# A change to a kernel

A Trainium2 kernel in raw Bass. Each change is traced through the code before it is run; then its result is given, and at the end why.

## The inputs

From the reference program:

~~~python
kernel_name = 'mk_macaron_d2_jaxref_r8_4e11c7'
~~~

The reference program's inputs, by name, type and shape:

~~~text
L0_attn_hidden_states: float32 [1, 1024, 512]
L0_attn_w_qkv: float32 [768, 512]
L0_attn_b_qkv: float32 [768]
L0_attn_w_dense: float32 [512, 512]
L0_attn_b_dense: float32 [512]
L0_ffn_gate_w: float32 [16, 512]
L0_ffn_bias: float32 [16]
L0_ffn_Wg: float32 [16, 256, 512]
L0_ffn_Wu: float32 [16, 256, 512]
L0_ffn_Wd: float32 [16, 512, 256]
L0_ffn_Sg: float32 [256, 512]
L0_ffn_Su: float32 [256, 512]
L0_ffn_Sd: float32 [512, 256]
L1_attn_Wqkv: float32 [512, 384]
L1_attn_bqkv: float32 [384]
L1_attn_Wo: float32 [128, 512]
L1_attn_bo: float32 [512]
L1_ffn_up: float32 [16, 32, 128]
L1_ffn_down: float32 [16, 128, 32]
L1_ffn_perm: int32 [512]
~~~

## The kernel

This version passes the check below. Parts that the changes do not touch are left out, as marked.

~~~python
from contextlib import ExitStack
import concourse.bass as bass
from concourse import mybir
ALU = mybir.AluOpType
ACT = mybir.ActivationFunctionType
AX = mybir.AxisListType
F32 = mybir.dt.float32
F32R = mybir.dt.float32r
BF16 = mybir.dt.bfloat16
I32 = mybir.dt.int32
U32 = mybir.dt.uint32
P = 128
S = 1024
# ... lines 14 to 228 left out
            before = sb("before", [P, P], BF16)
# ... lines 230 to 877 left out
def butterfly_layer(m, name, out):
# ... lines 879 to 881 left out
    TC = CH // P
# ... lines 883 to 1039 left out
def full_attention_layer(m, name):
# ... lines 1041 to 1043 left out
    with ExitStack() as ctx:
# ... lines 1045 to 1074 left out
        TC = CH // P
# ... lines 1076 to 1261 left out
def causal_attention_layer(m, name, split):
# ... lines 1263 to 1275 left out
    with ExitStack() as outer:
# ... lines 1277 to 1280 left out
        consts, stack_in, ones_done = sem("consts"), sem("stack_in"), sem("ones_done")
# ... lines 1282 to 1296 left out
        with ExitStack() as ctx:
# ... lines 1298 to 1522 left out
            TC = CH // P
# ... lines 1524 to 1537 left out
            mx_done, mx_read, neg_chain, neg_done, neg_turn, neg_read = (
                sem("mx_done"), sem("mx_read"), sem("neg_chain"), sem("neg_done"), sem("neg_turn"), sem("neg_read"))
# ... lines 1540 to 1543 left out
            MAX_UNITS = [(t, kc, h) for c in range(NCH) for t in range((c + 1) * TC - 1, c * TC - 1, -1)
                         for kc in range(c + 1) for h in range(QPK)]
            NMU = len(MAX_UNITS)
            HALF0 = sum(t < TC for t, _, _ in MAX_UNITS)
# ... lines 1548 to 1556 left out
            with nc.Block() as block:
# ... lines 1558 to 1564 left out
                    project_sp(sp)
                    for s in range(NPB):
                        sp.wait_ge(part_out[s], 16 * len(range(s, len(TURN), NPB)))
                    sp.wait_ge(vt_done, 1)
                    sp.dma_start(wd_raw[:, :, :], m.dram["w_dense"][:, 0:KT // 2, :]).then_inc(dense_in, 16)
                    sp.dma_start(b_out[:, :], m.dram["b_dense"].rearrange("(a h) -> a h", a=1).broadcast_to([P, H])).then_inc(dense_in, 16)
                    def put_maxima(gn, h):
                        sp.wait_ge(neg_read, gn * NCH + h + 1)
                        for a in range(MROWS):
                            sp.dma_start(qs[STACK + a:STACK + a + 1, queries(gn):queries(gn) + QG].rearrange(
                                "a (h s) -> a h s", h=QPK)[:, :, h * CH:(h + 1) * CH],
                                neg_turned[h][a * QPK:(a + 1) * QPK, :]).then_inc(neg_in[h], 16)
                    for g in range(KV):
                        if g == 0:
                            load(1)
                            put_maxima(0, 0)
                        put_maxima(g, 1)
                        if g + 2 < KV:
                            load(g + 2)
                        if g == KT // 2:
                            sp.wait_ge(wd_ready, KT // 2)
                            sp.dma_start(wd_raw[:, :, :], m.dram["w_dense"][:, KT // 2:KT, :]).then_inc(dense_in, 16)
                        if g + 1 < KV:
                            put_maxima(g + 1, 0)
                @block.gpsimd
                def _(pool):
                    def split_maxima(gn, h):
                        base = gn * sum(NEG_OPS) + sum(NEG_OPS[:h])
                        k = 0
                        pool.wait_ge(mx_read, gn * NMU + (NMU if h else HALF0))
                        source = top[:, h * TC:(h + 1) * TC, :]
                        nc.gpsimd.tensor_scalar(neg[:, :, :], source, -1.0, None, ALU.mult).then_inc(neg_chain, 1)
                        k += 1
                        pool.wait_ge(neg_chain, base + k)
                        if some(gn * NCH + h - 1):
                            pool.wait_ge(neg_turn, gn * NCH + h - 1)
                        nc.gpsimd.tensor_copy(neg_parts[h][:, :, 0, :], neg[:, :, :]).then_inc(neg_chain, 1)
                        k += 1
                        pool.wait_ge(neg_chain, base + k)
                        nc.gpsimd.tensor_tensor(left[:, :, :], neg[:, :, :], neg_parts[h][:, :, 0, :], ALU.subtract).then_inc(neg_chain, 1)
                        k += 1
                        pool.wait_ge(neg_chain, base + k)
                        nc.gpsimd.tensor_copy(neg_parts[h][:, :, 1, :], left[:, :, :]).then_inc(neg_chain, 1)
                        k += 1
                        pool.wait_ge(neg_chain, base + k)
                        nc.gpsimd.tensor_tensor(neg_parts[h][:, :, 2, :], left[:, :, :], neg_parts[h][:, :, 1, :],
                                                ALU.subtract).then_inc(neg_done, 1)
                    def values(g):
                        pool.wait_ge(pv_done, g * NS + 1)
                        nc.gpsimd.tensor_copy(v_now[:, :, :], v_all[:, :, g:g + 1, :].rearrange(
                            "p t a d -> p t (a d)")).then_inc(v_ready, 1)
                    def mask(g, u):
                        c, kb = STEPS[u]
                        o = kb * P - c * CH
                        pool.wait_ge(exp_done, g * (NS * QPK) + ((u + 1) * QPK + BANKS))
                        nc.gpsimd.affine_select(prob[u % PROBS][:, :, o:o + P], prob[u % PROBS][:, :, o:o + P], [[0, QPK], [1, P]],
                                                ALU.is_ge, 0.0, base=0, channel_multiplier=-1).then_inc(masked, 1)
                    def prepare_dense(g):
                        if g == 0:
                            pool.wait_ge(dense_in, 32)
                        if g == KT // 2:
                            pool.wait_ge(dense_in, 48)
                        if g < KT:
                            raw = wd_raw[:, g % (KT // 2), :]
                            nc.gpsimd.tensor_copy(wd_hi[:, g, :], raw).then_inc(wd_half, 1)
                            pool.wait_ge(wd_half, g + 1)
                            nc.gpsimd.tensor_tensor(wd_lo[:, g, :], raw, wd_hi[:, g, :].bitcast(F32),
                                                    ALU.subtract).then_inc(wd_ready, 1)
                        nc.gpsimd.tensor_tensor(m.x[:, g, :], m.x[:, g, :], b_out[:, :], ALU.add).then_inc(x_biased, 1)
                    def group(g, first, more):
                        if not first:
                            split_maxima(g, 1)
                        for u in range(NS):
                            if u in DIAGONAL:
                                mask(g, u)
                            if u == 0:
                                values(g)
                            if u == C0 - 1 and more:
                                split_maxima(g + 1, 0)
                            if u == C0 + 3:
# ... lines 1645 to 1653 stand in the diff
                    next_rstd(m, pool)
                @block.tensor
                def _(pe):
                    def maximum(gn, i):
                        t, kc, h = MAX_UNITS[i]
                        mu = gn * NMU + i
                        if i == 0:
                            pe.wait_ge(stack_in, (gn + 1) * (16 * LOADS))
                        if some(mu - (BANKS - 1)):
                            pe.wait_ge(mx_read, mu - (BANKS - 1))
                        w = min(CH, (t + 1) * P - kc * CH)
                        at = queries(gn) + h * S + t * P
                        nc.tensor.matmul(mx[i % BANKS][:, 0:w], qs[0:STACK, at:at + P],
                                         ks[0:STACK, gn * S + kc * CH:gn * S + kc * CH + w], start=True, stop=True).then_inc(mx_done, 1)
                    def turn_maxima(gn, h):
                        pe.wait_ge(neg_done, gn * NCH + h + 1)
                        if gn * NCH + h >= 1:
                            pe.wait_ge(neg_read, gn * NCH + h)
                        for u in range(TC):
                            last = nc.tensor.transpose(small[0:MROWS * QPK, u * P:(u + 1) * P],
                                                       neg_parts[h][:, u, :, :].rearrange("p a h -> p (a h)"), ident[:, :])
                        last.then_inc(neg_turn, 1)
                    def scores(g, u, h):
                        c, kb = STEPS[u]
                        pe.wait_ge(exp_done, g * (NS * QPK) + (u * QPK + h + 1))
                        o = max(0, kb * P - c * CH)
                        b = (u * QPK + h) % BANKS
                        at = queries(g) + h * S + c * CH
                        nc.tensor.matmul(sc[b][:, o:CH], ks[0:STACK + MROWS, g * S + kb * P:g * S + (kb + 1) * P],
                                         qs[0:STACK + MROWS, at + o:at + CH],
                                         start=True, stop=True).then_inc(sc_done, 1)
                    def values(g, u):
                        c, kb = STEPS[u]
                        if u in DIAGONAL:
                            pe.wait_ge(masked, g * len(DIAGONAL) + (DIAGONAL.index(u) + 1))
                        else:
                            pe.wait_ge(exp_done, g * (NS * QPK) + ((u + 1) * QPK + BANKS))
                        if u == 0:
                            pe.wait_ge(v_ready, g + 1)
                        if kb == 0:
                            pe.wait_ge(po_read, g * NCH + (c + 1))
                        o = max(0, kb * P - c * CH)
                        for h in range(QPK):
                            last = nc.tensor.matmul(po[2 * HD * h:2 * HD * (h + 1), o:CH], v_now[:, kb, :],
                                                    prob[u % PROBS][:, h, o:CH], start=(kb == 0), stop=(kb == (c + 1) * TC - 1))
                        last.then_inc(pv_done, 1)
                    def turn_output(g, c):
                        pe.wait_ge(po_read, g * NCH + (c + 2))
                        for u in range(TC):
                            last = nc.tensor.transpose(small_f[:, u * P:(u + 1) * P], out_t[:, u * P:(u + 1) * P], m.ident[:, :])
                        last.then_inc(out_turn, 1)
                    def group(g, first, more):
                        for u in range(NS):
                            if u == 0 or u == C0:
                                pe.wait_ge(neg_in[STEPS[u][0]], g * (16 * MROWS) + 16 * MROWS)
                            for h in range(QPK):
                                scores(g, u, h)
                                if more:
                                    maximum(g + 1, UPS * u + h)
                                if h == 2 and u >= 2:
                                    values(g, u - 2)
                                elif h == 2 and not first:
                                    values(g - 1, NS - 2 + u)
                            if u == 1 and not first:
                                pe.wait_ge(ctx_done, g * NCH)
                                turn_maxima(g, 1)
                            if u == 3 and not first:
                                pe.wait_ge(neg_read, g * NCH + 2)
                                turn_output(g - 1, 1)
                            if u == C0 + 1 and more:
                                pe.wait_ge(ctx_done, g * NCH + 1)
                                turn_maxima(g + 1, 0)
                            if u == C0 + 4:
                                if more:
                                    pe.wait_ge(neg_read, g * NCH + NCH + 1)
                                else:
                                    pe.wait_ge(ctx_done, g * NCH + 1)
                                turn_output(g, 0)
                    project_pe(pe)
                    pe.sem_inc(pv_done, 1)
                    pe.sem_inc(out_turn, 1)
                    pe.wait_ge(consts, 1)
# ... lines 1736 to 1742 stand in the diff
                    pe.wait_ge(v_done, NCH)
                    pe.wait_ge(cos_done, len(TURN))
                    def turn_context(t):
                        if t == 0:
                            pe.wait_ge(mx_read, KV * NMU)
                        if t % TC == 0:
                            pe.wait_ge(ctx_done, KV * NCH + t // TC)
                        transpose_tile(m, pe, cm, xd[t % 2], t, ready=False)
                    def dense(t):
                        pe.wait_ge(cm.xt_lo, t + 1)
                        if t == 0:
                            pe.wait_ge(wd_ready, KT)
                        if t == 1:
                            pe.wait_ge(exp_done, KV * NS * QPK + BANKS)
                        if t >= 2:
                            pe.wait_ge(x_done, t - 1)
                        rows = slice(t * P, (t + 1) * P)
                        product(nc, yd[t % 2][:, :], [(m.xt_hi[:, k, rows], m.xt_lo[:, k, rows], wd_hi[:, k, :],
                                                       wd_lo[:, k, :]) for k in range(KT)]).then_inc(y_done, 1)
                    for g in range(KV):
                        group(g, g == 0, g < KV - 1)
                    values(KV - 1, NS - 2)
                    turn_context(0)
                    turn_context(1)
                    values(KV - 1, NS - 1)
                    dense(0)
                    turn_context(2)
                    dense(1)
                    turn_output(KV - 1, 1)
                    turn_context(3)
                    for t in range(2, T):
                        dense(t)
                        if t + 2 < T:
                            turn_context(t + 2)
                @block.scalar
                def _(act):
                    def read_maxima(gn, h):
                        act.wait_ge(neg_turn, gn * NCH + h + 1)
                        if gn:
                            act.wait_ge(neg_in[h], gn * (16 * MROWS))
                        nc.scalar.copy(neg_turned[h][:, :], small[0:MROWS * QPK, 0:CH]).then_inc(neg_read, 1)
                    def read_output(g, c):
                        act.wait_ge(pv_done, g * NS + ((C0, NS)[c] + 1))
                        act.wait_ge(out_turn, g * NCH + (c + 1))
                        nc.scalar.copy(out_t[:, :], po[:, :]).then_inc(po_read, 1)
                    def group(g, first, more):
                        for u in range(NS):
                            c, kb = STEPS[u]
                            o = max(0, kb * P - c * CH)
                            if some(g * NS + u - 1):
                                act.wait_ge(pv_done, g * NS + u - 1)
                            for h in range(QPK):
                                act.wait_ge(sc_done, g * (NS * QPK) + (u * QPK + h + 1))
                                nc.scalar.activation(prob[u % PROBS][:, h, o:CH], sc[(u * QPK + h) % BANKS][:, o:CH], ACT.Exp,
                                                     scale=SCALE).then_inc(exp_done, 1)
                                if u == 2 and h == 0 and not first:
                                    read_maxima(g, 1)
                            if u == 1 and not first:
                                read_output(g - 1, 1)
                            if u == C0 + 1:
                                read_output(g, 0)
                            if u == C0 + 2 and more:
                                read_maxima(g + 1, 0)
                    project_act(act)
                    nc.scalar.activation(warm[:, :], m.ident[0:1, 0:1], ACT.Exp).then_inc(exp_done, BANKS)
                    for h in range(NCH):
                        read_maxima(0, h)
                    for g in range(KV):
                        group(g, g == 0, g < KV - 1)
                    for t in range(T):
                        hi_tile(m, act, cm, xd[t % 2], t)
                        if t == 1:
                            read_output(KV - 1, 1)
                @block.vector
                def _(dve):
                    def maximum(gn, i):
                        t, kc, h = MAX_UNITS[i]
                        w = min(CH, (t + 1) * P - kc * CH)
                        if i == 0 and some(gn):
                            dve.wait_ge(neg_done, gn * NCH - 1)
                        if i == HALF0 and some(gn):
                            dve.wait_ge(neg_done, gn * NCH)
# ... lines 1825 to 1881 left out
        self.both = sb("gather_spread", [P, 2 * KT, H], F32R)
# ... lines 1883 to 2034 left out
~~~

## The check

Each version is built for the chip and then run in the instruction-level simulator with its race detector on. The run must end, and the outputs must be finite and agree with the reference within bounds. A version can fail by a data race, a semaphore race, a deadlock, NaN or inf, wrong values, a read of memory that it has not written, or a refusal by the build. The simulator fills memory that was never written with NaN and refuses most reads of bytes that still belong to an earlier tile. The race detector takes semaphore waits and drains, with what follows from them, as order. Queue order serves between TensorE's matmuls and transposes, except in the row-tile case below; on another engine it does not order a compute instruction's write after an earlier compute instruction's read, whatever the distance. It also counts as data races, when nothing orders them, two engines on one PSUM bank and 32-partition quadrant, reads included; two matmuls from different row tiles of one tiling mode into one bank and quadrant; and two Pool instructions in which different Q7 cores both read or both write the same 16 partitions, the cores being counted from each operand's start partition. A wait on an engine's compute instruction covers its earlier compute instructions. Most reads of SBUF or PSUM bytes last written under another tensor's name are refused, padding included.

## Change 1, to the kernel above

~~~diff
--- before.py
+++ after.py
@@ -1645,9 +1645,8 @@
                                 prepare_dense(g)
                     project_pool(pool)
                     pool.wait_ge(rest_done, len(TURN))
+                    split_maxima(0, 0)
                     nc.gpsimd.memset(ks[STACK:STACK + MROWS, :], 1.0).then_inc(ones_done, 1)
-                    pool.wait_ge(ones_done, 1)
-                    split_maxima(0, 0)
                     split_maxima(0, 1)
                     for g in range(KV):
                         group(g, g == 0, g < KV - 1)
@@ -1736,7 +1735,7 @@
                     pe.wait_ge(sin_done, len(TURN))
                     for i in range(NMU):
                         maximum(0, i)
-                        if i == HALF0 + 1:
+                        if i == HALF0 + 4:
                             turn_maxima(0, 0)
                     turn_maxima(0, 1)
                     pe.wait_ge(ones_done, 1)
~~~

### Trace

1. The hunks.
- Hunk 1 (Pool block): `split_maxima(0, 0)` moves ahead of the memset of `ks[STACK:STACK + MROWS, :]`, and `pool.wait_ge(ones_done, 1)` is removed. It touches `ks`, `neg`, `left`, `neg_parts[0]`, `neg_parts[1]`, `top`, `ones_done`, `neg_chain`, `neg_done` and `mx_read`.
- Hunk 2 (PE block): `turn_maxima(0, 0)` is issued after `maximum(0, HALF0 + 4)` instead of `HALF0 + 1`. It touches the PSUM tensors `small` and `mx[i % BANKS]`, and `neg_done`, `neg_turn`, `mx_read`.

2. The new Pool order has eleven instructions.
- Split 0 (A1 to A5): A1 writes `neg` from `top`, A2 copies into `neg_parts[0]`, A3 writes `left`, A4 copies, and A5 reads `left` and increments `neg_done` to 1.
- Then comes M, the memset, with `then_inc(ones_done, 1)`.
- Split 1 (B1 to B5) follows.
- `neg_chain` runs 1 to 4 in split 0. `NEG_OPS` is left out; four increments per split fit a base of 4 for h=1.
- No count changes, since M never touched `neg_chain`.

3. Who needed the removed wait? In the old order it placed M's completion before A1. PE keeps its own `pe.wait_ge(ones_done, 1)` ahead of `scores`, which reads `ks[0:STACK + MROWS, ...]`. `maximum` reads only `ks[0:STACK, ...]`, disjoint from M's rows. The data dependence on the ones is closed by PE's wait.

4. Are `neg` and `left` reused safely between the splits? B1 writes `neg`, last read by A3. A4 was preceded by `pool.wait_ge(neg_chain, base + k)` with value 3, so A3 had completed. B3 writes `left`, last read by A5. B3 follows the wait `neg_chain >= 6` on B2, and the check states that a wait on an engine's compute instruction covers its earlier compute instructions. Both reuses are ordered.

5. Is M ordered against its new predecessor A5? No Pool wait stands between them. `neg_done` is awaited by PE and DVE in the printed lines, not by Pool.
- A5 writes `neg_parts[0][:, :, 2, :]` from partition 0 over the full partition range. The PE transposes it against `ident` into 128 columns per `u`, so it has 128 partitions. Core k writes partitions 16k to 16k+15.
- M writes `ks[STACK:STACK + MROWS, :]`. MROWS is 3 by the three slices 0, 1, 2 of `neg_parts`.
- The value of STACK is left out. It is above 0, because `maximum` contracts over `qs[0:STACK, ...]`. STACK + MROWS is at most 128.
- The check counts cores from each operand's start partition, so core 0 writes partitions STACK to STACK+2.
- In A5 those partitions belong to core STACK/16, for example core 4 for 64 or core 6 for 96. The PE operands stack head dimensions over partitions, which places STACK well above 16.
- The Trainium skill, "GPSIMD Engine Reference", warns that consecutive Pool instructions are no barrier between Q7 cores: a core starts the next instruction as soon as it ends its own share.
- Two different cores therefore write the same 16 partitions with nothing between them, which the check lists as a data race.

6. Is M ordered against its successor B1? B1 is preceded only by `pool.wait_ge(mx_read, gn * NMU + (NMU if h else HALF0))`, that is `mx_read >= NMU`.
- DVE raises that count from `mx_done`, which PE's `maximum` raises.
- PE reaches `pe.wait_ge(ones_done, 1)` only after `turn_maxima(0, 1)`, later than every `maximum(0, i)`.
- The chain does carry A5: PE waits `neg_done >= 1` at i = HALF0+4, before the remaining maxima. M comes after A5, so it is not covered.
- B1 writes `neg[:, :, :]` from partition 0, and M writes from partition STACK with core 0. This is a second unordered pair of the same kind. The removed wait closed exactly this case between M and A1.

7. Can hunk 2 deadlock or be skipped?
- With S = 1024, h in 0..1 and a 512-column chunk (CH itself is left out), TC = 4. Then HALF0 = 4·QPK and NMU = 12·QPK.
- `h == 2` needs QPK of at least 3, so HALF0+4 < NMU and the turn still fires.
- `turn_maxima(0, 0)` waits `neg_done >= 1`, which needs `mx_read >= HALF0`. That is reachable from maxima already issued.
- For gn = 0 the printed DVE waits on `neg_done` are skipped if `some(0)` is false; `some` is left out. At i == HALF0 the value is 0 in any case.
- B2 waits on `neg_turn` only for value 0, and `turn_maxima(0, 1)` waits `neg_read >= 1`, which follows `neg_turn >= 1`. No cycle forms.

8. Does the later turn clash in PSUM? `small` is written by the transposes and read by ACT after `act.wait_ge(neg_turn, ...)`. Its allocation against `mx` is left out. Maxima ran both before and after the turn in either position, with the same `mx_read` waits. The printed lines show no new conflict.

9. Weighing. Hunk 2 is a harmless shift, the semaphore counts stand, and the build has no new operand. The fault lies in hunk 1. The memset has no ordering against A5 before it or B1 after it, on any schedule, and it uses core 0 on partitions that another core writes. The finding depends on STACK being 16 or more and on `neg_parts` spanning those partitions, both implied by the printed uses. The forecast is a data race between Pool instructions, met first at M after A5.

Verdict before the run: it fails with a data race (chance of passing: 10 in 100).

### Result

The version failed with a data race.

~~~text
RaceCondition: Serialization hazard (Pool instruction with Q7 core 6 writing SBUF partitions 96-111 then Pool instruction with Q7 core 0 writing SBUF partitions 96-111): the earlier instruction is Pool instruction #180 and engine Pool is only synchronized with Pool instructions through #179 when the current instruction issues; two Q7 cores both reading, or both writing, the same 16 SBUF partitions at the same time can corrupt data and hang the Pool engine (seen on trn2 hardware). Make the Pool engine wait for the earlier instruction's completion before it issues the current one.
Earlier instruction:
I-6647 :  PL TensorTensor wait:S[causal1_neg_chain]>=4 out=[dt.bfloat16@causal1_neg_parts0_set+8:[[48, 128], [12, 4], [1, 4]]] in=[dt.float32@causal1_left_set:[[16, 128], [1, 16]], dt.bfloat16@causal1_neg_parts0_set+4:[[48, 128], [12, 4], [1, 4]]] op=AluOpType.subtract  update:S[causal1_neg_done]++1
Current instruction:
I-6648 :  PL Memset out=[dt.bfloat16@ks_set+786432:[[8192, 3], [1, 8192]]] mode=Const constant=16256  update:S[causal1_ones_done]++1
~~~

## Trying a fix

Steps 5 and 6 found it. Pool #180, `wait:S[causal1_neg_chain]>=4`, is A5; the `ks` memset starts at 786432/8192 = partition 96, so core 0 meets core 6. A repair that keeps the memset between the splits must supply a wait or an explicit drain on both sides: A5 before M, and M before B1.

~~~diff
--- before.py
+++ after.py
@@ -1647,5 +1647,7 @@
                     pool.wait_ge(rest_done, len(TURN))
                     split_maxima(0, 0)
+                    pool.wait_ge(neg_done, 1)
                     nc.gpsimd.memset(ks[STACK:STACK + MROWS, :], 1.0).then_inc(ones_done, 1)
+                    pool.wait_ge(ones_done, 1)
                     split_maxima(0, 1)
                     for g in range(KV):
~~~

A5 raises `neg_done` to 1 before M issues, and `ones_done` holds B1 until M completes. B5's increment follows the first wait, so neither threshold nor count changes. M depends on nothing in split 1, so no cycle forms. Split 0 stays ahead of M and the later turn remains. The small risk is a hidden fault in left-out lines, such as work before A1 that the old wait also covered. Chance of passing: 93 in 100.

The patched version passed the check.

The patched version passed, which confirms that the completion waits clear the report; it was not run on a chip. The pass does not show that each wait is needed, since neither was tested alone. The patch cures the fault. It keeps the memset between the two splits and the later turn, but puts back a `pool.wait_ge(ones_done, 1)` after the memset, which hunk 1 had removed. The memset can no longer overlap the end of split 0 or the start of split 1. The later `turn_maxima(0, 0)` was not run without the other hunk, so no run proves it alone.

## Why change 1 failed

The deciding rule comes from the check and the message: two different Q7 cores may not both write the same 16 partitions unordered, even in different tensors. Before the change `pool.wait_ge(rest_done, len(TURN))` stood before the memset and `pool.wait_ge(ones_done, 1)` after it. The message says that such an overlap can corrupt data and hang Pool on trn2.

The trace in hindsight. Step 5 decided it and holds: "Two different cores therefore write the same 16 partitions" names the reported pair.

That step had to guess the left-out STACK; the message puts the start of the memset at partition 96. The printed patterns bear out 128 partitions for `neg_parts`, MROWS = 3 and TC = 4, and give QPK = 4. Step 7's guesses then yield HALF0 = 16 and NMU = 48, so i = 20 is reached.

Steps 2, 7 and 8 rested on the left-out `NEG_OPS`, `some`, CH and PSUM allocation. Step 6's second pair, the memset against B1, is closed in the patched version by `pool.wait_ge(ones_done, 1)`; its failure alone was not run.

To carry over. When a Pool compute instruction is moved, or a wait near it is removed, compare it with the Pool instructions before and after it. Where different Q7 cores of the two both read or both write the same 16 partitions, a wait on the earlier one's completion, direct or through other engines, or an explicit drain must stand between them. Count cores from each operand's start partition, even where the tensors are unrelated.
